# A change to a kernel

A Trainium2 kernel in Tile. Each change is traced through the code before it is run; then its result is given, and at the end why.

## The inputs

From the reference program:

~~~python
kernel_name = 'mk_perceiver_d2_seqx_r2_5f44da'
~~~

The reference program's inputs, by name, type and shape:

~~~text
x: float32 [1, 256, 512]
ctx_1024: float32 [1, 25088, 512]
L0_xattn_W: float32 [512, 1024]
L0_xattn_b: float32 [512]
L0_attn_Wqkv: float32 [1536, 512]
L0_attn_bqkv: float32 [1536]
L0_attn_Wo: float32 [512, 512]
L0_attn_bo: float32 [512]
L0_ffn_gate_w: float32 [16, 512]
L0_ffn_gate_bias: float32 [16]
L0_ffn_w1: float32 [16, 384, 512]
L0_ffn_w2: float32 [16, 512, 384]
L0_ffn_w3: float32 [16, 384, 512]
L0_ffn_ws1: float32 [384, 512]
L0_ffn_ws2: float32 [512, 384]
L0_ffn_ws3: float32 [384, 512]
L1_xattn_Wq: float32 [512, 512]
L1_xattn_bq: float32 [512]
L1_xattn_Wk: float32 [512, 512]
L1_xattn_bk: float32 [512]
L1_xattn_Wv: float32 [512, 512]
L1_xattn_bv: float32 [512]
L1_xattn_Wo: float32 [512, 512]
L1_xattn_bo: float32 [512]
L1_attn_w_qkv: float32 [512, 1536]
L1_attn_b_qkv: float32 [1536]
L1_attn_w_o: float32 [512, 512]
L1_attn_b_o: float32 [512]
L1_ffn_gate_w: float32 [512, 8]
L1_ffn_gate_b: float32 [8]
L1_ffn_w1: float32 [8, 512, 2048]
L1_ffn_b1: float32 [8, 2048]
L1_ffn_w2: float32 [8, 2048, 512]
L1_ffn_b2: float32 [8, 512]
L1_ffn_ln_g: float32 [512]
L1_ffn_ln_b: float32 [512]
~~~

## The kernel

This version passes the check below. Parts that the changes do not touch are left out, as marked.

~~~python
import math
from contextlib import ExitStack
import concourse.bass as bass
import concourse.tile as tile
from concourse import mybir
from concourse.masks import make_identity
from concourse._compat import with_exitstack
F32 = mybir.dt.float32
AF = mybir.ActivationFunctionType
ALU = mybir.AluOpType
AX = mybir.AxisListType
PSUM = bass.MemoryType.PSUM
P = 128
D = 512
NT = 256
T = NT // P
DC = D // P
H = 16
HD = D // H
Q = H // 4
JC = 512
SUB = JC // P
NPRE = 9
LN_EPS = 1e-5
SCALE = 1.0 / math.sqrt(HD)
HB = D // 2
(R_L0X_B, R_L0A_BV, R_L0A_BO, R_L1X_BV, R_L1X_BO, R_L1A_BV, R_L1A_BO, R_LN_G, R_LN_B) = range(9)
C_L0A_BQ, C_L0A_BK, C_L1X_BQ, C_L1X_BK, C_L1A_BQ, C_L1A_BK = range(6)
NCOLS = 6
# ... lines 30 to 37 left out
):
    nc = tc.nc
    NCH = ctx_d.shape[0]
    NE0 = l0e_d.shape[0] - 1
    I0 = 384
    IC0 = I0 // P
    NE1, NHF = l1e_d.shape[0], l1e_d.shape[1]
    FH = l1b1_d.shape[2] // NHF * P
    FC = FH // P
    const = ctx.enter_context(tc.tile_pool(name="const", bufs=1))
    work = ctx.enter_context(tc.tile_pool(name="work", bufs=2))
    small = ctx.enter_context(tc.tile_pool(name="small", bufs=4))
    psum = ctx.enter_context(tc.tile_pool(name="psum", bufs=2, space=PSUM))
    ring = [f"b{k}" for k in range(6)]
    def take(what, shape=None):
        home = ring.pop(0)
        return psum.tile(shape or [P, 512], F32, tag=home, name=f"ps_{what}", bufs=1), home
    def give(home):
        ring.append(home)
    def ps_mm(shape=None):
        tile, home = take("mm", shape)
        give(home)
        return tile
    ps_sc = ps_mm
    def ps_ac(shape=None):
        return psum.tile(shape or [P, 512], F32, tag="ac", name="ps_ac", bufs=2)
    ctp_scope = ExitStack()
    ctp = ctp_scope.enter_context(tc.tile_pool(name="ctp", bufs=3, side="right"))
    ctx_scope = ExitStack()
    kvp = ctx_scope.enter_context(tc.tile_pool(name="kvp", bufs=3, side="right"))
    dram = ctx_scope.enter_context(
        tc.tile_pool(name="dram", bufs=1, space=bass.MemoryType.DRAM)
    )
    early_scope = ExitStack()
    early = early_scope.enter_context(tc.tile_pool(name="early", bufs=2, side="right"))
    l0_scope = ExitStack()
    l0 = l0_scope.enter_context(tc.tile_pool(name="l0", bufs=1))
    x = const.tile([P, T, D], F32, name="x")
    rows = {}
    def load_rows(pool, first, last):
        part = pool.tile([P, last + 1 - first, D], F32, name=f"rows{first}")
        nc.gpsimd.dma_start(out=part, in_=rows_d[first : last + 1].partition_broadcast(P))
        for k in range(first, last + 1):
            rows[k] = part[:, k - first, :]
    load_rows(kvp, R_L1X_BV, R_L1X_BO)
    grow = const.tile([P, NE0 + NE1], F32, name="grow")
    nc.gpsimd.dma_start(out=grow, in_=gate_rows_d.partition_broadcast(P))
    cols = const.tile([P, NCOLS, DC], F32, name="cols")
    nc.gpsimd.dma_start(out=cols, in_=cols_d)
    l0g_w = const.tile([P, DC, NE0], F32, name="l0g_w")
    nc.gpsimd.dma_start(out=l0g_w, in_=l0g_w_d)
    l1g_w = const.tile([P, DC, NE1], F32, name="l1g_w")
    nc.gpsimd.dma_start(out=l1g_w, in_=l1g_w_d)
    eps = const.tile([P, 1], F32, name="eps")
    nc.vector.memset(eps, LN_EPS)
    ident, low, ones, iota = (
        const.tile([P, P], F32, name=n) for n in ("ident", "low", "ones", "iota")
    )
    tri = const.tile([P, NE0, NE0], F32, name="tri")
    band = const.tile([P, 2 * P], F32, name="band")
# ... lines 98 to 119 left out
        def __lshift__(self, ins):
            tc.keep_in_program_order(ins)
    queue = InOrder()
    def norm_stats(src):
        st = small.tile([P, 6], F32, tag="bn_st", name="bn_st")
        nc.vector.bn_stats(out=st, in_=src)
        mv = small.tile([P, 2], F32, tag="bn_mv", name="bn_mv")
        nc.vector.bn_aggr(out=mv, in_=st)
        sd = small.tile([P, 1], F32, tag="bn_sd", name="bn_sd")
        nc.scalar.activation(sd, mv[:, 1:2], AF.Sqrt, bias=eps)
        rs = small.tile([P, 1], F32, tag="bn_rs", name="bn_rs")
        nc.vector.reciprocal(rs, sd)
        return mv[:, 0:1], rs
    def norm_T(roll=0, fill=None, untransposed=None, then=None):
        xT = work.tile([P, DC, NT], F32, tag="xT", name="xT", bufs=1)
        for t in range(T):
            mean, rs = norm_stats(x[:, t, :])
            xn = work.tile([P, D], F32, tag="xn", name="xn")
# ... lines 138 to 153 left out
    def add_row(row):
        for t in range(T):
            nc.vector.tensor_add(x[:, t, :], x[:, t, :], rows[row])
# ... lines 157 to 169 left out
    def project_out(oT, w):
        for t in range(T):
            ps = ps_mm()
            for dc in range(DC):
                queue << nc.tensor.matmul(
                    ps, oT[:, dc, t * P : (t + 1) * P], w[:, dc, :],
                    start=dc == 0, stop=dc == DC - 1,
                )
            nc.vector.tensor_add(x[:, t, :], x[:, t, :], ps)
    def self_attention(xT, wo, col_q, row_v, row_o, blocks, load_qkv, fill):
        with tc.tile_pool(name="sa", bufs=1) as sa:
            v = sa.tile([P, T, D], F32, name="v_sa")
            oT = sa.tile([P, DC, NT], F32, name="oT")
            qT = sa.tile([P, DC, NT], F32, name="qT_sa")
            kT = sa.tile([P, DC, NT], F32, name="kT_sa")
            with tc.tile_pool(name="saw", bufs=1) as saw:
# ... lines 186 to 198 left out
            with tc.tile_pool(name="sas", bufs=2) as sas:
# ... lines 200 to 202 left out
    def attention_blocks(sas, qT, kT, v, oT, blocks, fill):
        def weights(t, qp):
# ... lines 205 to 217 left out
            e = sas.tile([P, 4, 2, nk], F32, tag="e_sa", name="e_sa", padded_shape=[P, 4, 2, 256])
            nm = small.tile([P, 4, 2], F32, tag="nm_sa", name="nm_sa")
            sm = small.tile([P, 4, 2], F32, tag="sm_sa", name="sm_sa")
            for r in range(4):
                s = sas.tile([P, 2, nk], F32, tag="s_sa", name="s_sa", padded_shape=[P, 2, 256])
# ... lines 223 to 231 left out
            rc = small.tile([P, 4, 2], F32, tag="rc_sa", name="rc_sa")
# ... lines 233 to 238 left out
        def attend(t, qp, e):
            keys, _ = blocks[t]
            pT = sas.tile([P, 4, 2, 2, P], F32, tag="pT", name="pT", bufs=1)
# ... lines 242 to 260 left out
        pending = None
# ... lines 262 to 270 left out
    def window_attention(xT, wqkv, wo, col_q, row_v, row_o):
        wq, wk, wv = wqkv
        HT = P // 2
        with tc.tile_pool(name="wa", bufs=1) as wa, tc.tile_pool(name="was", bufs=2) as was:
            v, v_swapped = (wa.tile([P, T, D], F32, name=n) for n in ("v_wa", "v_swapped"))
            qT, kT, oT = (wa.tile([P, DC, NT], F32, name=n) for n in ("qT_wa", "kT_wa", "oT_wa"))
# ... lines 277 to 291 left out
            def weights(qp):
# ... lines 293 to 304 left out
                e = was.tile([P, 4, 2 * T, HT], F32, tag="e_wa", name="e_wa")
                nm, sm, rc = (was.tile([P, 4, 2 * T], F32, tag=n, name=n) for n in ("nm_wa", "sm_wa", "rc_wa"))
# ... lines 307 to 319 left out
            def transposed(e):
                pT = was.tile([P, 4, T, P], F32, tag="pT_wa", name="pT_wa")
# ... lines 322 to 378 left out
    def rank_of(pool, vals, shape):
        n = shape[-1]
        pairs = [*shape, n]
        if len(shape) == 2:
            other, own, earlier = vals.unsqueeze(1), vals.unsqueeze(2), tri[:, :n, :n]
        else:
            other, own, earlier = vals.unsqueeze(2), vals.unsqueeze(3), tri[:, :n, :n].unsqueeze(1)
        gt = pool.tile(pairs, F32, tag=f"gt{n}", name="gt", bufs=1)
        eq = pool.tile(pairs, F32, tag=f"eq{n}", name="eq", bufs=1)
        nc.vector.tensor_tensor(eq, other.to_broadcast(pairs), own.to_broadcast(pairs), ALU.is_equal)
        nc.vector.tensor_tensor(gt, other.to_broadcast(pairs), own.to_broadcast(pairs), ALU.is_gt)
        nc.vector.tensor_mul(eq, eq, earlier.to_broadcast(pairs))
        nc.vector.tensor_add(gt, gt, eq)
        rank = pool.tile(shape, F32, name="rank", bufs=1)
        nc.vector.tensor_reduce(rank, gt, AX.X, ALU.add)
        return rank
    def places_of(pool, chosen, n):
        ps = ps_mm([P, 2, T, n])
        for k, w in enumerate((low, ones)):
            queue << nc.tensor.matmul(ps[:, k], w, chosen, start=True, stop=True)
        count = pool.tile([P, 2, T, n], F32, name="count", bufs=1)
        nc.vector.tensor_copy(count, ps)
        place, total = count[:, 0], pool.tile([P, n], F32, name="total", bufs=1)
        assert T == 2
        nc.vector.tensor_add(total, count[:, 1, 0, :], count[:, 1, 1, :])
        nc.vector.tensor_add(place[:, 1, :], place[:, 1, :], count[:, 1, 0, :])
        return place, total
    def logits(w, n):
        ps = ps_mm([P, T, n])
        def make(xT, t):
            for dc in range(DC):
                queue << nc.tensor.matmul(
                    ps[:, t, :], xT[:, dc, t * P : (t + 1) * P], w[:, dc, :],
                    start=dc == 0, stop=dc == DC - 1,
                )
        return ps, make
    def quarter(t, i, j):
        return t[:, 2 * i : 2 * i + 2, HB * j : HB * (j + 1)]
    whole = [kvp.tile([P, DC, D], F32, name=f"whole{k}", bufs=1) for k in range(2)]
    sums = [kvp.tile([P, 4, 2, HB], F32, name=f"sums{k}", bufs=1) for k in range(2)]
    W_A11, W_A12, W_A22, W_S1, W_S2, W_S3, W_S4 = range(7)
    def weight(k, a):
        if a >= W_S1:
            return sums[k][:, a - W_S1]
        return quarter(whole[k], int(a == W_A12 or a == W_A22), int(a == W_A22))
    def load_weights(k, matrix, ct=None, c=None):
        for j in range(2):
            half = slice(2 * j, 2 * j + 2)
            nc.sync.dma_start(out=whole[k][:, half, :], in_=l1x_w_d[:, matrix, half, :])
            if ct is not None:
                nc.sync.dma_start(out=ct[:, half, :], in_=ctx_d[c][:, half, :])
        a21 = quarter(whole[k], 0, 1)
        nc.vector.tensor_add(weight(k, W_S1), a21, weight(k, W_A22))
        nc.vector.tensor_sub(weight(k, W_S2), weight(k, W_S1), weight(k, W_A11))
        nc.vector.tensor_sub(weight(k, W_S3), weight(k, W_A11), a21)
        nc.vector.tensor_sub(weight(k, W_S4), weight(k, W_A12), weight(k, W_S2))
    def key_bias(i):
        return cols[:, C_L1X_BK, 2 * i : 2 * i + 2].unsqueeze(2).to_broadcast([P, 2, HB])
    def value_bias(i):
        return rows[R_L1X_BV][:, HB * i : HB * (i + 1)].unsqueeze(1).to_broadcast([P, 2, HB])
    dbk = kvp.tile([P, 2], F32, name="dbk", bufs=1)
    nc.vector.tensor_sub(dbk, cols[:, C_L1X_BK, 2:4], cols[:, C_L1X_BK, 0:2])
    dbv = kvp.tile([P, HB], F32, name="dbv", bufs=1)
    nc.vector.tensor_sub(dbv, rows[R_L1X_BV][:, HB:], rows[R_L1X_BV][:, :HB])
    def chunk_sums(ct):
        ts = ctp.tile([P, 4, 2, HB], F32, tag="ts", name="ts", bufs=2)
        def steps():
            b11, b12, b21, b22 = (quarter(ct, i, j) for i in range(2) for j in range(2))
            for k, (a, b) in enumerate(((b12, b11), (b22, ts[:, 0]), (b22, b12), (ts[:, 1], b21))):
                queue << nc.gpsimd.tensor_sub(ts[:, k], a, b)
                yield
        return ts, steps()
    def full(ps, fixed, moving, start, stop):
        queue << nc.tensor.matmul(ps, fixed, moving, start=start, stop=stop)
    def narrow(ps, fixed, moving, start, stop):
        for r in range(4):
            part = slice(32 * r, 32 * r + 32)
            queue << nc.tensor.matmul(
                ps[part], fixed[:, part], moving, start=start, stop=stop, skip_group_check=True
            )
    def seven(ct, ts, out, is_key, times_of):
        def times(a, b):
            ps, home = take("kv", [P, 2, HB])
            w = weight(0 if is_key else 1, a)
            fixed, moving = (w, b) if is_key else (b, w)
            for m in range(2):
                for d in range(2):
                    times_of(ps[:, m, :], fixed[:, d, m * P : (m + 1) * P], moving[:, d, :], d == 0, d == 1)
            return ps, home
        def c(i, j):
            return quarter(out, i, j) if is_key else quarter(out, j, i)
# ... lines 470 to 489 left out
    csum = const.tile([P, DC, NCH], F32, name="csum")
    kv_d = [dram.tile([2, P, DC * JC], F32, name=f"kv{c}") for c in range(NPRE)]
    summed = set()
    def chunk_sum(c, ct):
        if c in summed:
            return
        summed.add(c)
        for dc in range(DC):
            junk = early.tile([P, JC], F32, tag="junk", name="junk")
            nc.scalar.activation(junk, ct[:, dc, :], AF.Identity, accum_out=csum[:, dc, c : c + 1])
    def load_sum(c):
        if c % 5 in (1, 3):
            ct = early.tile([P, DC, JC], F32, tag="cs", name="cs")
        else:
            ct = ctp.tile([P, DC, JC], F32, tag="ct", name="ct")
        nc.sync.dma_start(out=ct, in_=ctx_d[c])
        chunk_sum(c, ct)
    def early_load(c):
        if c + 1 < FIRST:
            ct = early.tile([P, DC, JC], F32, tag="ck", name="ck")
        else:
            ct = ctp.tile([P, DC, JC], F32, tag="ct", name="ct")
        if c == 0:
            load_weights(0, 1, ct, c)
        else:
            nc.sync.dma_start(out=ct, in_=ctx_d[c])
        chunk_sum(c, ct)
        loaded[c] = ct, *chunk_sums(ct)
    loaded = {}
    def early_chunk(c):
        ct, ts, steps = loaded[c]
        for _ in steps:
            pass
        kT = kvp.tile([P, DC, JC], F32, tag="kT", name="kT", bufs=2)
        for part in range(2):
            if part == 0:
                out = kvp.tile([P, DC, JC], F32, tag="kT", name="kT", bufs=2)
            else:
                out = kvp.tile([P, SUB, D], F32, tag="v", name="v", bufs=2)
# ... lines 529 to 536 left out
    def store():
        for to, out in unstored:
            queue << nc.gpsimd.dma_start(out=to, in_=out)
        unstored.clear()
    FIRST = 7
# ... lines 542 to 548 left out
    l0w = l0a_scope.enter_context(tc.tile_pool(name="l0w", bufs=1))
    l0a_wo = l0w.tile([P, DC, D], F32, name="l0a_wo")
    l0xw_scope = ExitStack()
    l0xw = l0xw_scope.enter_context(tc.tile_pool(name="l0xw", bufs=1))
    l0x_w = l0xw.tile([P, 2 * DC, D], F32, name="l0x_w")
# ... lines 554 to 561 left out
        for _ in units:
# ... lines 563 to 571 left out
    def early_rest():
        yield from early_chunk(FIRST - 1)
        for c in range(FIRST, NPRE):
            if c + 1 < NPRE:
                early_load(c + 1)
            yield from early_chunk(c)
    unmade = early_rest()
    def early_fill(n):
        for _ in range(2 * n):
            next(unmade, 0)
    for _ in range(9):
        next(unmade)
    add_row(R_L0X_B)
    for t in range(T):
        ps = ps_mm()
# ... lines 587 to 590 left out
        nc.vector.tensor_add(x[:, t, :], x[:, t, :], ps)
    nc.sync.dma_start(out=l0a_wo, in_=l0a_wo_d)
    cmean = const.tile([P, DC], F32, name="cmean")
    nc.vector.tensor_reduce(cmean, csum, AX.X, ALU.add)
    nc.vector.tensor_scalar(cmean, cmean, 1.0 / (NCH * JC), None, ALU.mult)
    cmean_b = work.tile([P, D], F32, tag="tmp", name="cmean_b").rearrange("p (c j) -> p c j", c=DC)
    nc.vector.tensor_copy(cmean_b, cmean.unsqueeze(2).to_broadcast([P, DC, P]))
    ps = ps_mm()
    for k in range(DC):
        queue << nc.tensor.matmul(ps, cmean_b[:, k, :], l0x_w[:, DC + k, :], start=k == 0, stop=k == DC - 1)
# ... lines 601 to 603 left out
    def l0a_qkv(pool):
        w = pool.tile([P, DC, 3 * D], F32, name="l0a_wqkv")
        nc.sync.dma_start(out=w, in_=l0a_wqkv_d)
        return [w[:, :, k * D : (k + 1) * D] for k in range(3)]
    self_attention(
        lambda: norm_T(fill=early_fill), l0a_wo, C_L0A_BQ, R_L0A_BV, R_L0A_BO,
        [([0], band[:, P:]), ([0, 1], band)], l0a_qkv, fill=early_fill,
    )
# ... lines 612 to 614 left out
    moe0 = moe_scope.enter_context(tc.tile_pool(name="moe0", bufs=2))
    ps = ps_mm([P, P])
    queue << nc.tensor.matmul(ps, ones, low, start=True, stop=True)
    nc.vector.tensor_copy(iota, ps)
    NDENSE = (4 * NT) // (P + 1)
    NSPARSE = NE0 - NDENSE
    xns = []
    TE = [P, T, NE0]
    ps, make = logits(l0g_w, NE0)
    xT = norm_T(fill=early_fill, untransposed=xns)
    for t in range(T):
        make(xT, t)
    def mini(shape, name, dtype=F32):
        return moe0.tile(shape, dtype, name=name, bufs=1)
    def expert_weights(which):
        w13 = moe0.tile([P, 2, DC, I0], F32, tag="we0", name="we0", bufs=3)
        w2 = ctp.tile([P, DC, JC], F32, tag="ct", name="we0o")[:, :IC0, :]
        a = 2 * DC * I0
        for to, part in ((w13.rearrange("p k c i -> p (k c i)"), slice(a)), (w2.rearrange("p i h -> p (i h)"), slice(a, None))):
            if isinstance(which, int):
                nc.sync.dma_start(out=to, in_=l0e_d[which, :, part])
            else:
                nc.sync.dma_start(
                    out=to, in_=l0e_d[bass.ds(which, 1), :, part].rearrange("a p w -> p (a w)")
                )
        return w13[:, 0], w13[:, 1], w2
    def hidden(weights):
        w1, w3, w2 = weights
        hT = moe0.tile([P, IC0, NT], F32, tag="hT0", name="hT0")
        for ic in range(IC0):
            gu = ps_sc([P, 2, NT])
            for k, wk in enumerate((w1, w3)):
                for dc in range(DC):
                    queue << nc.tensor.matmul(
                        gu[:, k, :], wk[:, dc, ic * P : (ic + 1) * P], xT[:, dc, :],
                        start=dc == 0, stop=dc == DC - 1,
                    )
            sg = moe0.tile([P, IC0 * P], F32, tag="sg", name="sg")
            nc.scalar.activation(sg[:, :NT], gu[:, 0, :], AF.Silu)
            nc.vector.tensor_mul(hT[:, ic, :], sg[:, :NT], gu[:, 1, :])
        return hT, w2
    def add_outputs(hT, w2, gates):
        for t in range(T):
            ps = ps_ac()
            for ic in range(IC0):
                queue << nc.tensor.matmul(
                    ps, hT[:, ic, t * P : (t + 1) * P], w2[:, ic, :],
                    start=ic == 0, stop=ic == IC0 - 1,
                )
            if gates is not None:
                nc.vector.scalar_tensor_tensor(
                    x[:, t, :], ps, gates[:, t, :], x[:, t, :], ALU.mult, ALU.add
                )
            else:
                nc.vector.tensor_add(x[:, t, :], x[:, t, :], ps)
    shared_weights = expert_weights(NE0)
    score, sb = mini(TE, "score"), mini(TE, "sb")
    nc.scalar.activation(score, ps, AF.Sigmoid)
    nc.vector.tensor_add(sb, score, grow[:, :NE0].unsqueeze(1).to_broadcast(TE))
    g = sb.rearrange("p t (g e) -> p (t g) e", g=4)
    pair = mini([P, T * 4, 6], "pair")
    nc.vector.tensor_add(pair[:, :, 0:3], g[:, :, 0:3], g[:, :, 1:4])
    nc.vector.tensor_add(pair[:, :, 3:5], g[:, :, 0:2], g[:, :, 2:4])
    nc.vector.tensor_add(pair[:, :, 5:6], g[:, :, 0:1], g[:, :, 3:4])
    gs = mini([P, T, 4], "gs")
    nc.vector.tensor_reduce(gs.rearrange("p t g -> p (t g)"), pair, AX.X, ALU.max)
    gm, below = mini([P, T, 4], "gm"), mini([P, T, 4], "below")
    nc.vector.tensor_scalar(gm, rank_of(moe0, gs, [P, T, 4]), 2.0, None, ALU.is_lt)
    nc.vector.tensor_scalar(below, gm, 1.0, 1e30, ALU.subtract, ALU.mult)
    m = mini(TE, "msk")
    m3 = m.rearrange("p t (g e) -> p (t g) e", g=4)
    by_group = [P, T * 4, 4]
    nc.vector.tensor_mul(m3, g, gm.rearrange("p t g -> p (t g)").unsqueeze(2).to_broadcast(by_group))
    nc.vector.tensor_add(m3, m3, below.rearrange("p t g -> p (t g)").unsqueeze(2).to_broadcast(by_group))
    sel = mini(TE, "sel")
    nc.vector.tensor_scalar(sel, rank_of(moe0, m, TE), 4.0, None, ALU.is_lt)
    early_fill(2)
    expert_i = mini([1, NE0], "expert_i", mybir.dt.int32)
    gates, place1 = mini(TE, "gates"), mini([P, T, NSPARSE], "place1")
    def slots():
        places, counts = places_of(moe0, sel, NE0)
        EE = [P, NE0, NE0]
        order = rank_of(moe0, counts, [P, NE0])
        there = mini(EE, "there")
        nc.vector.tensor_tensor(
            there, order.unsqueeze(1).to_broadcast(EE), iota[:, :NE0].unsqueeze(2).to_broadcast(EE), ALU.is_equal
        )
        number, expert = mini([1, NE0, NE0], "number"), mini([1, NE0], "expert")
        nc.vector.tensor_mul(number, there[0:1], iota[0:1, :NE0].unsqueeze(1).to_broadcast([1, NE0, NE0]))
        nc.vector.tensor_reduce(expert, number, AX.X, ALU.add)
        nc.vector.tensor_copy(expert_i, expert)
        w, den = mini(TE, "w0"), mini([P, T], "den")
        nc.vector.tensor_mul(w, score, sel)
        nc.vector.tensor_reduce(den, w, AX.X, ALU.add)
        nc.vector.tensor_scalar(den, den, 1e-20, None, ALU.add)
        nc.vector.reciprocal(den, den)
        nc.vector.scalar_tensor_tensor(
            w, w, 2.5, den.unsqueeze(2).to_broadcast(TE), ALU.mult, ALU.mult
        )
        chosen1 = mini(TE, "chosen1")
        nc.vector.scalar_tensor_tensor(chosen1, places, 1.0, sel, ALU.add, ALU.mult)
        picked = moe0.tile([P, T, NE0, NE0], F32, tag=f"gt{NE0}", name="picked", bufs=1)
        for to, of, first in ((gates, w, 0), (place1, chosen1, NDENSE)):
            shape = [P, T, NE0 - first, NE0]
            nc.vector.tensor_mul(
                picked[:, :, first:, :], of.unsqueeze(2).to_broadcast(shape),
                there[:, first:, :].unsqueeze(1).to_broadcast(shape),
            )
            nc.vector.tensor_reduce(to, picked[:, :, first:, :], AX.X, ALU.add)
        nc.vector.tensor_scalar(place1, place1, -1.0, None, ALU.add)
    slots()
    early_fill(NPRE * 7)
    store()
    pending = [*hidden(shared_weights), None]
    def slot_weights(s):
        e = nc.values_load(
            expert_i[0:1, s : s + 1], engines=(mybir.EngineType.SP,), min_val=0, max_val=NE0 - 1,
            skip_runtime_bounds_check_because="the sum over a row of zeros with a single one, times the index",
        )
        return expert_weights(e)
    def gathered(s):
        g, gw = (moe0.tile([P, T, P], F32, tag=n, name=n) for n in ("g0", "gw0"))
        for t in range(T):
            at = place1[:, t, s - NDENSE : s - NDENSE + 1]
            nc.vector.tensor_scalar(g[:, t, :], iota, at, None, ALU.is_equal)
            nc.vector.tensor_scalar(gw[:, t, :], iota, at, gates[:, t, s : s + 1], ALU.is_equal, ALU.mult)
        ps = ps_mm([P, DC, P])
        for dc in range(DC):
            for t in range(T):
                queue << nc.tensor.matmul(
                    ps[:, dc, :], xns[t][:, dc * P : (dc + 1) * P], g[:, t, :],
                    start=t == 0, stop=t == T - 1,
                )
        xg = moe0.tile([P, DC, P], F32, tag="xg0", name="xg0")
        nc.vector.tensor_copy(xg, ps)
        tp = ps_mm([P, T, P])
        for t in range(T):
            queue << nc.tensor.transpose(tp[:, t, :], gw[:, t, :], ident)
        to = moe0.tile([P, T, P], F32, tag="to0", name="to0")
        nc.scalar.copy(to, tp)
        return xg, to
    def hidden_of(xg, weights):
        w1, w3, w2 = weights
        halves_ = []
        for wk in (w1, w3):
            ps = ps_mm([P, IC0, P])
            for ic in range(IC0):
                for dc in range(DC):
                    queue << nc.tensor.matmul(
                        ps[:, ic, :], wk[:, dc, ic * P : (ic + 1) * P], xg[:, dc, :],
                        start=dc == 0, stop=dc == DC - 1,
                    )
            halves_.append(ps)
        sg = moe0.tile([P, IC0 * P], F32, tag="sg", name="sg")
        nc.scalar.activation(sg, halves_[0].rearrange("p i j -> p (i j)"), AF.Silu)
        hT = moe0.tile([P, IC0, NT], F32, tag="hT0", name="hT0")[:, :, :P]
        nc.vector.tensor_mul(hT, sg.rearrange("p (i j) -> p i j", i=IC0), halves_[1])
        return hT, w2
    y = None
    def scatter(to, o, first, last):
        for t in range(T):
            queue << nc.tensor.matmul(
                y[t], to[:, t, :], o, start=first, stop=last, skip_group_check=True
            )
    for s in range(NDENSE):
        h = hidden(slot_weights(s))
        if s == NDENSE - 1:
            xg, to = gathered(NDENSE)
        add_outputs(*pending)
        pending = [*h, gates[:, :, s : s + 1]]
    finished, now = [], None
    for s in range(NDENSE, NE0):
        h = hidden_of(xg, slot_weights(s))
        following = gathered(s + 1) if s + 1 < NE0 else (None, None)
        def outputs(hT, w2, to):
            out = ps_mm()
            for ic in range(IC0):
                queue << nc.tensor.matmul(
                    out, hT[:, ic, :], w2[:, ic, :], start=ic == 0, stop=ic == IC0 - 1
                )
            o = moe0.tile([P, D], F32, tag="o0", name="o0")
            nc.vector.tensor_copy(o, out)
            finished.append((to, o))
        if now is None:
            add_outputs(*pending)
            y = [ps_ac() for _ in range(T)]
        else:
            if finished:
                scatter(*finished.pop(0), s == NDENSE + 2, False)
            outputs(*now)
        now = (*h, to)
        xg, to = following
    outputs(*now)
    scatter(*finished.pop(0), False, False)
    scatter(*finished.pop(0), False, True)
    for t in range(T):
        nc.vector.tensor_add(x[:, t, :], x[:, t, :], y[t])
    moe_scope.close()
    with tc.tile_pool(name="xa", bufs=2) as xa:
        e_like = xa.tile([P, H // 2, NT], F32, tag="e", name="wq", bufs=4)
        wq = e_like.rearrange("p a b -> p (a b)").rearrange("p (c d) -> p c d", c=DC)
        nc.sync.dma_start(out=wq, in_=l1x_w_d[:, 0])
        late = list(range(NPRE, NCH))
        sequence, n = [], 0
        for k in range(NCH):
            if n * NCH <= k * NPRE and n < NPRE:
                sequence.append(n)
                n += 1
            else:
                sequence.append(late[k - n])
        cts, kTs, vs_of = {}, {}, {}
        homes = {("kT", k): None for k in range(2)} | {("kTp", 0): None}
        def key_tile(c):
            home = next(h for h in homes if homes[h] is None)
            homes[home] = c
            if home[0] == "kT":
                kTs[c] = kvp.tile([P, DC, JC], F32, tag="kT", name="kT", bufs=2)
            else:
                kTs[c] = xa.tile([P, DC, JC], F32, tag="kTp", name="kTp", bufs=1)
        def finished(c):
            homes[next(h for h in homes if homes[h] == c)] = None
        made = set()
        def load(k):
            if k < len(late):
                cts[k] = ctp.tile([P, DC, JC], F32, tag="ct", name="ct")
                nc.sync.dma_start(out=cts[k], in_=ctx_d[late[k]])
        def values_by_block(c, ct, v):
            for s in range(SUB):
                for j in range(2):
                    half = slice(HB * j, HB * (j + 1))
                    ps, home = take("kv", [P, HB])
                    for d in range(DC):
# ... lines 847 to 854 left out
        def projections():
# ... lines 856 to 860 left out
            for k, c in enumerate(late):
# ... lines 862 to 870 left out
                v = kvp.tile([P, SUB, D], F32, tag="v", name="v", bufs=2)
# ... lines 872 to 890 left out
        def fill(upto):
            nonlocal done
            while done < min(upto, total):
                for _ in range(groups[done]):
                    next(stream)
                done += 1
        fill(5)
        qT = xa.tile([P, DC, NT], F32, name="qT", bufs=1)
# ... lines 899 to 901 left out
        def restore(c):
            key_tile(c)
            nc.sync.dma_start(out=kTs[c].rearrange("p c j -> p (c j)"), in_=kv_d[c][0])
            vp = xa.tile([P, SUB, D], F32, tag="vp", name="vp", bufs=1)
            nc.sync.dma_start(out=vp.rearrange("p s d -> p (s d)"), in_=kv_d[c][1])
            for s in range(SUB):
                vs_of[c, s] = vp[:, s, :]
        def scores(c, s, qp, e, nm, sm, between, finally_):
# ... lines 910 to 934 left out
            return homes_of[2:]
        def attend(first, last, qp, es, v):
            for i in range(2):
                for r in range(4):
                    h = 4 * (2 * qp + i) + r
                    queue << nc.tensor.matmul(
                        acc[qp][32 * r : 32 * r + 32, i, :],
                        v[:, h * HD : (h + 1) * HD], es[qp][:, 4 * i + r, :],
                        start=first and i == 0, stop=last, skip_group_check=True,
                    )
        def inverse(sm):
            rc = small.tile([P, H], F32, tag="rc", name="rc")
            queue << nc.vector.reciprocal(rc, sm.rearrange("p q r -> p (q r)"))
            return rc
        def scaled(c, s, rc, engines=(nc.gpsimd,)):
            vs = xa.tile([P, D], F32, tag="vs", name="vs", bufs=3)
            n = H // len(engines)
            for k, engine in enumerate(engines):
                heads = slice(k * n, (k + 1) * n)
                queue << engine.tensor_mul(
                    vs.rearrange("p (h d) -> p h d", h=H)[:, heads],
                    vs_of[c, s].rearrange("p (h d) -> p h d", h=H)[:, heads],
                    rc[:, heads].unsqueeze(2).to_broadcast([P, n, HD]),
                )
            return vs
        halves_of = NCH * SUB * 2
        due = [(0, done), (halves_of, total)]
        for at, c in enumerate(sequence):
# ... lines 963 to 969 left out
        plan, at = [done], due[0]
        while at[0] < halves_of:
            slope, to = max(((d[1] - at[1]) / (d[0] - at[0]), d) for d in due if d[0] > at[0])
            plan += [math.ceil(at[1] + slope * k) for k in range(1, to[0] - at[0] + 1)]
            at = to
        pending, n, waiting = None, 0, []
        restore(sequence[0])
        for c, following in zip(sequence, [*sequence[1:], None]):
            for s in range(SUB):
# ... lines 979 to 981 left out
                nm = small.tile([P, Q, 4], F32, tag="nm", name="nm")
                sm = small.tile([P, Q, 4], F32, tag="sm", name="sm")
                es = []
                for qp in range(2):
                    e = xa.tile([P, H // 2, NT], F32, tag="e", name="e", bufs=4)
                    es.append(e)
                    def finally_():
                        if qp == 0 and pending is not None:
                            pc, ps, psm = pending[2]
                            pending[1][1] = scaled(pc, ps, inverse(psm))
                    def between():
                        if done < plan[n + 1] and groups[done] == 1:
                            fill(done + 1)
# ... lines 995 to 1001 left out
                    while waiting:
                        attend(*waiting.pop())
                    if pending is not None:
                        waiting.append((*pending[0], qp, *pending[1]))
                pending = ((n == 2, n == halves_of), [es, None], [c, s, sm])
            finished(c)
        pc, ps, psm = pending[2]
        pending[1][1] = scaled(pc, ps, inverse(psm), engines=(nc.vector, nc.gpsimd))
        attend(*waiting.pop())
        for qp in range(2):
            attend(*pending[0], qp, *pending[1])
        def weights_there(tag, source):
            w = ctp.tile([P, DC, JC], F32, tag="ct", name="wct") if tag == "ct" else (
                ctp.tile([P, 4, 2, HB], F32, tag="ts", name="wts", bufs=2)
                .rearrange("p a b c -> p (a b c)").rearrange("p (a b) -> p a b", a=DC)
            )
            nc.sync.dma_start(out=w, in_=source)
            return w
# ... lines 1020 to 1022 left out
        oT = xa.tile([P, DC, NT], F32, tag="oT", name="oT", bufs=1)
# ... lines 1024 to 1027 left out
    late_pool = ctx.enter_context(tc.tile_pool(name="late", bufs=1))
    load_rows(late_pool, R_L1A_BV, R_LN_B)
    l1b2 = late_pool.tile([NE1, D], F32, name="l1b2")
    nc.gpsimd.dma_start(out=l1b2, in_=l1b2_d)
    slot = late_pool.tile([P, P], F32, name="slot")
    ps = ps_mm([P, P])
# ... lines 1034 to 1036 left out
    ffn = ffn_scope.enter_context(tc.tile_pool(name="ffn", bufs=2))
# ... lines 1038 to 1040 left out
    ep = experts.enter_context(tc.tile_pool(name="experts", bufs=2))
    xns = []
    ps, make = logits(l1g_w, NE1)
    xT = norm_T(untransposed=xns, then=make)
    y = [ps_ac() for _ in range(T)]
    def mini(shape, name, dtype=F32):
        return ep.tile(shape, dtype, name=name, bufs=1)
    TE = [P, T, NE1]
# ... lines 1049 to 1053 left out
    NI = NE1 + (2 * NT - NE1) // P
    places, counts = places_of(ep, keep, NE1)
# ... lines 1056 to 1059 left out
    EE = [P, NE1, NE1]
    ahead2, before = mini(EE, "ahead2"), mini([P, NE1], "before")
# ... lines 1062 to 1065 left out
    IE = [1, NI, NE1]
    ended, expert = mini(IE, "ended"), mini([1, NI + 1], "expert")
# ... lines 1068 to 1074 left out
    expert_i = mini([1, NI + 1], "expert_i", mybir.dt.int32)
    nc.vector.tensor_copy(expert_i, expert)
    loaded = {}
    def load(item):
# ... lines 1079 to 1082 left out
        b1 = ffn.tile([P, NHF * FC], F32, tag="b1", name="b1")
        parts = []
        for hf in range(NHF):
            wt = ffn.tile([P, DC * FH + FC * D], F32, tag="we1", name="we1", bufs=4)
# ... lines 1087 to 1095 left out
    nc.vector.tensor_reduce(nm, lg, AX.X, ALU.max, negate=True)
# ... lines 1097 to 1103 left out
    KTE = [P, 2, T, NE1]
    of, both = mini(KTE, "of"), mini([P, 2, 2, T], "both")
# ... lines 1106 to 1110 left out
    def gathered(item):
        at = ep.tile([P, 2, T], F32, tag="at", name="at")
        nc.vector.tensor_scalar(at, both[:, 0], float(-item * P), None, ALU.add)
        g = ep.tile([P, T, P], F32, tag="g", name="g")
        for t in range(T):
            nc.vector.tensor_scalar(g[:, t, :], iota, at[:, 0, t : t + 1], None, ALU.is_equal)
            nc.vector.scalar_tensor_tensor(
                g[:, t, :], iota, at[:, 1, t : t + 1], g[:, t, :], ALU.is_equal, ALU.add
            )
        ps = ps_mm([P, DC, P])
        for dc in range(DC):
            for t in range(T):
                queue << nc.tensor.matmul(
                    ps[:, dc, :], xns[t][:, dc * P : (dc + 1) * P], g[:, t, :],
                    start=t == 0, stop=t == T - 1,
                )
        xg = ep.tile([P, DC, P], F32, tag="xg", name="xg")
        nc.vector.tensor_copy(xg, ps)
        return xg
    rows_of = mini([P, 2, 2, T, P], "rows_of")
    def weights_and_rows():
# ... lines 1132 to 1140 left out
        for t in range(T):
            tp = ps_mm([NE1, P])
            queue << nc.tensor.transpose(tp, pr[:, t, :], ident)
            prT = ep.tile([NE1, P], F32, tag="prT", name="prT")
            nc.vector.tensor_copy(prT, tp)
            queue << nc.tensor.matmul(y[t], prT, l1b2, start=True, stop=False, skip_group_check=True)
        for k in range(2):
            diag = ep.tile([P, 2, T, P], F32, tag="diag", name="diag")
# ... lines 1149 to 1154 left out
    def scatter(item, o, last):
        s = ep.tile([P, 2, T, P], F32, tag="s", name="s")
        for j in range(2):
            nc.vector.scalar_tensor_tensor(
                s[:, j], rows_of[:, 0, j], slot[:, item : item + 1], rows_of[:, 1, j],
                ALU.is_equal, ALU.mult,
            )
        nc.vector.tensor_add(s[:, 0], s[:, 0], s[:, 1])
        for t in range(T):
            queue << nc.tensor.matmul(
                y[t], s[:, 0, t, :], o, start=False, stop=last, skip_group_check=True
            )
    def run_items(which, final):
        pending, finished, out, home = None, None, None, None
        def outputs():
            nonlocal finished, out, home
            item, hf, hT, wt = pending
            if hf == 0:
                out, home = take("out")
            w2 = wt[:, DC * FH :].rearrange("p (f h) -> p f h", h=D)
            for fc in range(FC):
                queue << nc.tensor.matmul(
                    out, hT[:, fc, :], w2[:, fc, :],
                    start=hf == fc == 0, stop=hf == NHF - 1 and fc == FC - 1,
                )
            if hf == NHF - 1:
                o = ep.tile([P, D], F32, tag="o", name="o")
                nc.vector.tensor_copy(o, out)
                give(home)
                finished = item, o
        xg = gathered(which[0])
        for item in which:
# ... lines 1187 to 1189 left out
            for hf, wt in enumerate(parts):
# ... lines 1191 to 1198 left out
                hT = ep.tile([P, FC, P], F32, tag="hT1", name="hT1")
# ... lines 1200 to 1220 left out
        skip_runtime_bounds_check_because="the number of items, bounded by its definition",
# ... lines 1222 to 1226 left out
    for t in range(T):
        mean, rs = norm_stats(y[t])
        yn = work.tile([P, D], F32, tag="xn", name="yn")
# ... lines 1230 to 1234 left out
def _by_partition(w):
    k, n = w.shape
    return w.reshape(k // P, P, n).transpose(1, 0, 2)
# ... lines 1238 to 1257 left out
    def packed(parts):
        return np.concatenate([_by_partition(w).reshape(P, -1) for w in parts], axis=1)
# ... lines 1260 to 1266 left out
    w1, w2 = i["L1_ffn_w1"], i["L1_ffn_w2"]
# ... lines 1268 to 1278 left out
def kernel(**inputs):
# ... lines 1280 to 1286 left out
    for name, a in _layout({k: _np.asarray(v) for k, v in inputs.items()}).items():
        arrays[f"in_{name}_dram"] = a
        args.append(nc.dram_tensor(f"in_{name}_dram", a.shape, _mybir.dt.from_np(a.dtype), kind="ExternalInput").ap())
    args.append(nc.dram_tensor("out_0_dram", (NT, D), F32, kind="ExternalOutput").ap())
# ... lines 1291 to 1295 left out
~~~

## The check

Each version is built for the chip and then run in the instruction-level simulator with its race detector on. The run must end, and the outputs must be finite and agree with the reference within bounds. A version can fail by a data race, a semaphore race, a deadlock, NaN or inf, wrong values, a read of memory that it has not written, or a refusal by the build. The simulator fills memory that was never written with NaN and refuses most reads of bytes that still belong to an earlier tile. Tile gives a tile its slot at its first write; tiles of one tag take their slots in the order in which the code first writes them, while other ready work may be reordered; a deadlock over slots is found when the kernel is built.

## Change 1, to the kernel above

~~~diff
--- before.py
+++ after.py
@@ -618,6 +618,7 @@
     nc.vector.tensor_copy(iota, ps)
     NDENSE = (4 * NT) // (P + 1)
     NSPARSE = NE0 - NDENSE
+    SMALL = 4 * 32 // 4
     xns = []
     TE = [P, T, NE0]
     ps, make = logits(l0g_w, NE0)
@@ -653,8 +654,8 @@
             nc.scalar.activation(sg[:, :NT], gu[:, 0, :], AF.Silu)
             nc.vector.tensor_mul(hT[:, ic, :], sg[:, :NT], gu[:, 1, :])
         return hT, w2
-    def add_outputs(hT, w2, gates):
-        for t in range(T):
+    def add_outputs(hT, w2, gates, tiles=range(T)):
+        for t in tiles:
             ps = ps_ac()
             for ic in range(IC0):
                 queue << nc.tensor.matmul(
@@ -689,7 +690,7 @@
     sel = mini(TE, "sel")
     nc.vector.tensor_scalar(sel, rank_of(moe0, m, TE), 4.0, None, ALU.is_lt)
     early_fill(2)
-    expert_i = mini([1, NE0], "expert_i", mybir.dt.int32)
+    expert_i = mini([1, NE0 + 1], "expert_i", mybir.dt.int32)
     gates, place1 = mini(TE, "gates"), mini([P, T, NSPARSE], "place1")
     def slots():
         places, counts = places_of(moe0, sel, NE0)
@@ -699,9 +700,12 @@
         nc.vector.tensor_tensor(
             there, order.unsqueeze(1).to_broadcast(EE), iota[:, :NE0].unsqueeze(2).to_broadcast(EE), ALU.is_equal
         )
-        number, expert = mini([1, NE0, NE0], "number"), mini([1, NE0], "expert")
+        number, expert = mini([1, NE0, NE0], "number"), mini([1, NE0 + 1], "expert")
         nc.vector.tensor_mul(number, there[0:1], iota[0:1, :NE0].unsqueeze(1).to_broadcast([1, NE0, NE0]))
-        nc.vector.tensor_reduce(expert, number, AX.X, ALU.add)
+        nc.vector.tensor_reduce(expert[:, :NE0], number, AX.X, ALU.add)
+        ninth = mini([1, NE0], "ninth")
+        nc.vector.tensor_mul(ninth, there[0:1, NDENSE + 1, :], counts[0:1])
+        nc.vector.tensor_reduce(expert[:, NE0:], ninth, AX.X, ALU.add)
         nc.vector.tensor_copy(expert_i, expert)
         w, den = mini(TE, "w0"), mini([P, T], "den")
         nc.vector.tensor_mul(w, score, sel)
@@ -726,18 +730,14 @@
     early_fill(NPRE * 7)
     store()
     pending = [*hidden(shared_weights), None]
-    def slot_weights(s):
-        e = nc.values_load(
+    def slot_number(s):
+        return nc.values_load(
             expert_i[0:1, s : s + 1], engines=(mybir.EngineType.SP,), min_val=0, max_val=NE0 - 1,
             skip_runtime_bounds_check_because="the sum over a row of zeros with a single one, times the index",
         )
-        return expert_weights(e)
-    def gathered(s):
-        g, gw = (moe0.tile([P, T, P], F32, tag=n, name=n) for n in ("g0", "gw0"))
-        for t in range(T):
-            at = place1[:, t, s - NDENSE : s - NDENSE + 1]
-            nc.vector.tensor_scalar(g[:, t, :], iota, at, None, ALU.is_equal)
-            nc.vector.tensor_scalar(gw[:, t, :], iota, at, gates[:, t, s : s + 1], ALU.is_equal, ALU.mult)
+    def slot_weights(s):
+        return expert_weights(slot_number(s))
+    def gather(g, gw):
         ps = ps_mm([P, DC, P])
         for dc in range(DC):
             for t in range(T):
@@ -753,6 +753,114 @@
         to = moe0.tile([P, T, P], F32, tag="to0", name="to0")
         nc.scalar.copy(to, tp)
         return xg, to
+    def tables():
+        return (moe0.tile([P, T, P], F32, tag=n, name=n) for n in ("g0", "gw0"))
+    def gathered(s, first=0):
+        g, gw = tables()
+        at = place1[:, :, s - NDENSE]
+        if first:
+            at = small.tile([P, T], F32, tag="beyond", name="beyond", bufs=1)
+            nc.vector.tensor_scalar(at, place1[:, :, s - NDENSE], float(-first), None, ALU.add)
+        for t in range(T):
+            nc.vector.tensor_scalar(g[:, t, :], iota, at[:, t : t + 1], None, ALU.is_equal)
+            nc.vector.tensor_scalar(
+                gw[:, t, :], iota, at[:, t : t + 1], gates[:, t, s : s + 1], ALU.is_equal, ALU.mult
+            )
+        return gather(g, gw)
+    def gathered_group(s):
+        g, gw = tables()
+        shape = [P, 4, SMALL]
+        for t in range(T):
+            by_slot = [a.rearrange("p (s j) -> p s j", s=4) for a in (g[:, t, :], gw[:, t, :])]
+            nc.vector.tensor_tensor(
+                by_slot[0], iota[:, :SMALL].unsqueeze(1).to_broadcast(shape),
+                place1[:, t, s - NDENSE : s - NDENSE + 4].unsqueeze(2).to_broadcast(shape), ALU.is_equal,
+            )
+            nc.vector.tensor_mul(
+                by_slot[1], by_slot[0], gates[:, t, s : s + 4].unsqueeze(2).to_broadcast(shape)
+            )
+        return gather(g, gw)
+    def group_weights(s):
+        n = DC * I0
+        def where(tile):
+            return tile.rearrange("p a b -> p (a b)")[:, :n]
+        w1 = [where(kvp.tile([P, DC, JC], F32, tag="kT", name="we0k", bufs=2)) for _ in range(2)]
+        w1 += [where(kvp.tile([P, SUB, D], F32, tag="v", name="we0v", bufs=2)) for _ in range(2)]
+        w3 = [
+            where(ctp.tile([P, 4, 2, HB], F32, tag="ts", name="we0t", bufs=2).rearrange("p a b c -> p a (b c)"))
+            for _ in range(2)
+        ]
+        pairs = [
+            moe0.tile([P, 2, DC, I0], F32, tag="we0", name="we0", bufs=3).rearrange("p k c i -> p k (c i)")
+            for _ in range(3)
+        ]
+        w3 += [pairs[0][:, k] for k in range(2)]
+        w2 = [pairs[1 + k // 2][:, k % 2] for k in range(4)]
+        es = [slot_number(s + k) for k in range(4)]
+        for part, tiles in enumerate((w1, w3, w2)):
+            for to, e in zip(tiles, es):
+                nc.sync.dma_start(
+                    out=to, in_=l0e_d[bass.ds(e, 1), :, n * part : n * (part + 1)].rearrange("a p w -> p (a w)")
+                )
+        return (
+            [[w.rearrange("p (c i) -> p c i", c=DC) for w in ws] for ws in (w1, w3)],
+            [w.rearrange("p (i h) -> p i h", i=IC0) for w in w2],
+        )
+    def beside(ps, fixed, moving, start, stop):
+        for k in range(4):
+            part = slice(SMALL * k, SMALL * (k + 1))
+            queue << nc.tensor.matmul(
+                ps[part], fixed[:, part], moving(k), start=start, stop=stop, skip_group_check=True
+            )
+    def add_scattered(to, o):
+        for t in range(T):
+            ps = ps_mm()
+            queue << nc.tensor.matmul(ps, to[:, t, :], o, start=True, stop=True)
+            nc.vector.tensor_add(x[:, t, :], x[:, t, :], ps)
+    def group(s):
+        (w1, w3), w2 = group_weights(s)
+        xg, to = gathered_group(s)
+        yield
+        both = []
+        for w in (w1, w3):
+            ps = ps_mm([P, I0])
+            for dc in range(DC):
+                beside(ps, xg[:, dc, :], lambda k: w[k][:, dc, :], dc == 0, dc == DC - 1)
+            both.append(ps)
+        h = moe0.tile([P, D], F32, tag="o0", name="h0")[:, :I0]
+        nc.scalar.activation(h, both[0], AF.Silu)
+        nc.vector.tensor_mul(h, h, both[1])
+        yield
+        tp = ps_mm([P, IC0, P])
+        for ic in range(IC0):
+            queue << nc.tensor.transpose(tp[:, ic, :], h[:, ic * P : (ic + 1) * P], ident)
+        hT = moe0.tile([P, DC, P], F32, tag="xg0", name="hTg")[:, :IC0]
+        nc.vector.tensor_copy(hT, tp)
+        yield
+        ps = ps_mm()
+        for ic in range(IC0):
+            beside(ps, hT[:, ic, :], lambda k: w2[k][:, ic, :], ic == 0, ic == IC0 - 1)
+        o = moe0.tile([P, D], F32, tag="o0", name="o0")
+        nc.vector.tensor_copy(o, ps)
+        yield
+        add_scattered(to, o)
+    def outputs_of(hT, w2):
+        ps = ps_mm()
+        for ic in range(IC0):
+            queue << nc.tensor.matmul(ps, hT[:, ic, :], w2[:, ic, :], start=ic == 0, stop=ic == IC0 - 1)
+        o = moe0.tile([P, D], F32, tag="o0", name="o0")
+        nc.vector.tensor_copy(o, ps)
+        return o
+    def single(s, first=0):
+        weights = slot_weights(s)
+        xg, to = gathered(s, first)
+        yield
+        h = hidden_of(xg, weights)
+        yield
+        yield
+        o = outputs_of(*h)
+        yield
+        add_scattered(to, o)
     def hidden_of(xg, weights):
         w1, w3, w2 = weights
         halves_ = []
@@ -770,45 +878,35 @@
         hT = moe0.tile([P, IC0, NT], F32, tag="hT0", name="hT0")[:, :, :P]
         nc.vector.tensor_mul(hT, sg.rearrange("p (i j) -> p i j", i=IC0), halves_[1])
         return hT, w2
-    y = None
-    def scatter(to, o, first, last):
-        for t in range(T):
-            queue << nc.tensor.matmul(
-                y[t], to[:, t, :], o, start=first, stop=last, skip_group_check=True
-            )
+    others = {1: group(NDENSE + 1), 3: group(NDENSE + 5), 5: single(NDENSE)}
+    last = None
     for s in range(NDENSE):
         h = hidden(slot_weights(s))
-        if s == NDENSE - 1:
-            xg, to = gathered(NDENSE)
-        add_outputs(*pending)
+        if last is not None:
+            next(last, None)
+            last = None
+        now = others.get(s)
+        if now is not None:
+            next(now)
+        add_outputs(*pending, tiles=range(1))
+        if now is not None:
+            next(now)
+        add_outputs(*pending, tiles=range(1, T))
+        if now is not None:
+            next(now)
+            last = now
+        if s + 1 in others:
+            next(others[s + 1])
         pending = [*h, gates[:, :, s : s + 1]]
-    finished, now = [], None
-    for s in range(NDENSE, NE0):
-        h = hidden_of(xg, slot_weights(s))
-        following = gathered(s + 1) if s + 1 < NE0 else (None, None)
-        def outputs(hT, w2, to):
-            out = ps_mm()
-            for ic in range(IC0):
-                queue << nc.tensor.matmul(
-                    out, hT[:, ic, :], w2[:, ic, :], start=ic == 0, stop=ic == IC0 - 1
-                )
-            o = moe0.tile([P, D], F32, tag="o0", name="o0")
-            nc.vector.tensor_copy(o, out)
-            finished.append((to, o))
-        if now is None:
-            add_outputs(*pending)
-            y = [ps_ac() for _ in range(T)]
-        else:
-            if finished:
-                scatter(*finished.pop(0), s == NDENSE + 2, False)
-            outputs(*now)
-        now = (*h, to)
-        xg, to = following
-    outputs(*now)
-    scatter(*finished.pop(0), False, False)
-    scatter(*finished.pop(0), False, True)
-    for t in range(T):
-        nc.vector.tensor_add(x[:, t, :], x[:, t, :], y[t])
+    add_outputs(*pending)
+    ninth = nc.values_load(
+        expert_i[0:1, NE0:], min_val=0, max_val=NT,
+        skip_runtime_bounds_check_because="a count of tokens",
+    )
+    with tc.If(ninth > SMALL):
+        for s in range(NDENSE + 1, NE0):
+            for _ in single(s, SMALL):
+                pass
     moe_scope.close()
     with tc.tile_pool(name="xa", bufs=2) as xa:
         e_like = xa.tile([P, H // 2, NT], F32, tag="e", name="wq", bufs=4)
~~~

### Trace

1. Hunks in order.
 - `SMALL = 4 * 32 // 4` = 32.
 - `add_outputs` gains `tiles`.
 - `expert_i` and `expert` grow to `[1, NE0 + 1]`; new mini `ninth`, filled from `there` and `counts`.
 - `slot_weights` is split into `slot_number` and `expert_weights`; `gathered` is split into `tables`, `gathered(s, first)` and `gather`; new tag `beyond`.
 - New `gathered_group`, `group_weights` (tags `kT`, `v`, `ts`, `we0`), `beside`, `add_scattered`, generators `group` and `single`, and `outputs_of`.
 - `scatter`, the `y` accumulators and the sparse loop go. The dense loop now advances the generators in `others`, then a `tc.If(ninth > SMALL)` block follows.

2. Constants. `NDENSE` = 1024 // 129 = 7. The `pair` code takes four groups of four experts, so `NE0` = 16 and `NSPARSE` = 9. `others` holds slots 8..11 at key 1, slots 12..15 at key 3, and slot 7 at key 5. All nine sparse slots are covered once. In `gathered_group(12)`, `place1[:, t, 5:9]` ends exactly at 9 and `gates[:, t, 12:16]` ends at 16. Indices hold.

3. Is `expert[:, NE0:]` written before `expert_i` copies it? The first reduce writes columns 0..15 from `number`, and the second writes column 16 from `ninth`. `there[0:1, 8, :]` is `[1, 16]`, `counts[0:1]` is `[1, 16]`, and the reduce gives `[1, 1]`. Every byte has a writer before `tensor_copy(expert_i, expert)`. The value is the token count of the ninth largest expert, which bounds slots 8..15.

4. Are the weight pieces cut correctly? `n = DC * I0` = 1536. `expert_weights` puts w1 at 0:1536, w3 at 1536:3072 and w2 from 3072, of width `IC0 * D` = 1536. `n * part` for part 0, 1, 2 gives the same cuts. `where` takes 1536 of 2048 elements from the `kT`, `v` and `ts` tiles, whose shapes match the tags' earlier ones. Nothing grows there.

5. Is `beside` legal? For k = 0..3 the output is partitions 32k..32k+31, with 32 fixed columns and 384 or 512 moving columns. The Trainium skill's PSUM page makes the `first_mm` clear local to bank × the quadrants written, so four groups in four quadrants of one bank do not disturb each other. 384 fp32 columns are 1536 bytes and 512 are 2048, both within a bank. Starts 0, 32, 64, 96 are the column tile starts. Legal.

6. Does the group arithmetic line up? Table column 32k+j is token j of slot s+k, and `place1` is -1 for tokens not chosen. The gate table is `by_slot[0]` times the gate, transposed into `to`, and `add_scattered` multiplies it by `o`. A token beyond place 31 matches nothing here, and `single(s, 32)` picks it up after subtraction of 32. 32 + 128 = 160 columns at most are covered for slots 8..15; the ninth of 16 counts summing to 1024 is at most 1024 // 9 = 113. Values agree.

7. Now the slots of tag `we0`, `bufs=3`. Tiles in order of first write:
 - #1 shared weights, read by `hidden(shared_weights)`.
 - #2 slot 0, read by `hidden` in trip s = 0.
 - At the end of trip 0, `s + 1 in others` is true for 1, so `next(others[1])` runs `group_weights(8)` and `gathered_group(8)` and stops at the first `yield`. `group_weights` makes `pairs`, three tiles: #3 for `w3[2]` and `w3[3]`, #4 for `w2[0]`, `w2[1]`, #5 for `w2[2]`, `w2[3]`.
 - In trip 1, `h = hidden(slot_weights(1))` makes #6.

 Three slots are occupied at most: #3 takes the one free slot, #4 the slot of #1 and #5 the slot of #2, once their readers have run. After that all three belong to the group.

8. Question: which of #3, #4, #5 is freed before #6 must be written? #3 is read only by `beside(ps, xg[:, dc, :], lambda k: w[k][:, dc, :], ...)` with `w` = `w3`, which sits after the first `yield`. #4 and #5 are read only by the `w2` `beside`, after the third `yield`. In trip 1 the first resume is `next(now)`, which stands below `h = hidden(slot_weights(1))`. Thus every reader that would free a slot is emitted after the matmuls that read #6.

9. Could the scheduler escape by moving the group's matmuls ahead of `hidden(1)`? Matmuls in `hidden` go through `queue <<`, and so do those in `beside`. The printed body of `__lshift__` is `tc.keep_in_program_order(ins)`, so both sets are pinned in code order on TensorE. Could #6 be first written before #3 instead? Tiles of one tag are first written in code order, so it may not overtake. Both exits are closed.

10. The cycle, written out: the DMA writing #6 needs a slot; the slot needs the `w3` or `w2` matmuls of `group(8)`; those stand behind the `gu` matmuls of `hidden` for slot 1; the first of those reads `w1` out of #6, which the DMA has not written. No token values, timing or left-out lines enter. The same shape recurs at trip 2 → 3 with `group(12)`. At key 5 `single` holds only one `we0` tile, so that one is fine.

11. Does the fourth `add_outputs` or another tag offer relief? `ct` has three buffers holding shared, slot 0 and slot 1 `w2`; the shared one is freed by trip 0's `add_outputs(*pending)`. It does not touch `we0`. The `kT`, `v` and `ts` tiles of the group wait for early chunks and `store()`, all emitted earlier, and do not close a cycle of their own. `h0`, `o0`, `xg0` and `to0` turn over with two buffers in code order.

12. The `tc.If` block: `ninth` is loaded for all engines, and every tile inside is first written inside. Its condition is reached only after the dense loop, so it cannot matter before the cycle in trip 1.

13. Weighing: no wrong index, operand or unwritten read was found. The one fault is the `we0` ring: a group takes all three slots before the next dense expert's weights are requested, while its readers are pinned behind that expert's matmuls. It is certain on every schedule and is met when slots are allocated at build. The forecast is a deadlock.

Verdict before the run: it deadlocks (chance of passing: 4 in 100).

### Result

The version deadlocked.

~~~text
DeadlockException: Deadlock detected!
Tile we0_2307 (needed by I-2309, InstDMACopy from kernel.py::638) is waiting for a slot of tag 'we0' (without tag= or offset=, a tile's tag is its name) of pool 'moe0' (bufs=3); all of that tag's slots are held by we0_2255, we0_2256, we0_2257.
If the tiles on a line above must be live at the same time, raise bufs= for their tag or give some of them another tag.
  line 1389, in kernel: with _tile.TileContext(nc) as tc:
~~~

## Trying a fix

Steps 7 to 10 found this fault: `we0_2307` is #6, slot 1's weights, and `we0_2255`, `we0_2256`, `we0_2257` are the three `pairs`. The repair must request a group's weights below `hidden(slot_weights(s))` of its own trip; the move covers keys 1, 3 and 5.

~~~diff
--- before.py
+++ after.py
@@ -889,4 +889,5 @@
         if now is not None:
             next(now)
+            next(now)
         add_outputs(*pending, tiles=range(1))
         if now is not None:
@@ -896,6 +897,4 @@
             next(now)
             last = now
-        if s + 1 in others:
-            next(others[s + 1])
         pending = [*h, gates[:, :, s : s + 1]]
     add_outputs(*pending)
~~~

In trip 1, slot 1's weights take the third `we0` slot first. The `pairs` then follow readers already emitted, and three resumes emit every `w3` and `w2` matmul before slot 2's weights are needed. Trip 3 repeats this. No tile is added. In trip 5 `hidden_of` waits for an `hT0` slot, but `add_outputs` precedes its reader. Left over are hidden risks in the `tc.If` block and the registers of `values_load`; a pass is likelier than not. Chance of passing: 77 in 100.

The patched version passed the check.

The run confirms that requesting `group(8)` and `group(12)` below `hidden` removes the deadlock and leaves the outputs within bounds; it was not run on a chip. The patch cures the fault and gives up the early start of weights and gathers. Key 5 moves too, though `single` takes one `we0` tile; that part was not tested alone. Raising `bufs` of `we0` to 4 would also break this cycle, if space allows, so the move is not the only repair; that was not run.

## Why change 1 failed

A tile past `bufs` gets its slot only when an earlier tile's last use has finished, and that use may not depend on, or be pinned in code order behind, an instruction that needs the new tile. This follows from the account of slots under "The check", the message of the failing run and the printed body of `__lshift__`. Before the change each trip asked for one `we0` tile, and `hidden` or `hidden_of` emitted its readers before the next request.

On a chip. The build stops while the instructions are being ordered, so no program exists and nothing reaches a chip.

The trace in hindsight. The forecast was right, and by the true cause. Step 7 decided it by numbering the `we0` tiles across the early `next(others[1])`; steps 8 to 10 placed the readers behind `hidden` and closed the ways out. Those steps hold. Recounted: `NDENSE` 7, nine sparse slots, 1536 elements per piece, 113 as the bound on the ninth count. The failing run settles the cycle in trip 1; it stopped there, so the repeat in trip 3 rests on the code. The pass of the patched version agrees with the group arithmetic of steps 3 to 6 on the check's inputs.

To carry over. When a generator is started early as a prefetch, count the slots of each tag it takes before its first `yield`, and check that at least one slot of that tag is still free, or can be freed without waiting for a reader of the next tile requested from it.
